# A change to a kernel

A Trainium2 kernel in raw Bass. Each change is traced through the code before it is run; then its result is given, and at the end why.

## The inputs

From the reference program:

~~~python
kernel_name = 'mk_conv_attn_hybrid_d2_conv_nhwc512_r4_eaf68a'
~~~

The reference program's inputs, by name, type and shape:

~~~text
x: float32 [16, 16, 16, 128]
L0_conv_w_qkv: float32 [1536, 128]
L0_conv_pos_embedding: float32 [15, 15]
L0_conv_w_out: float32 [128, 512]
L0_conv_b_out: float32 [128]
L1_attn_w_qkv: float32 [128, 384]
L1_attn_b_qkv: float32 [384]
L1_attn_w_out: float32 [128, 128]
L1_attn_b_out: float32 [128]
L1_ffn_router_w: float32 [8, 128]
L1_ffn_router_b: float32 [8]
L1_ffn_fc1_w: float32 [8, 512, 128]
L1_ffn_fc1_b: float32 [8, 512]
L1_ffn_fc2_w: float32 [8, 128, 256]
L1_ffn_fc2_b: float32 [8, 128]
~~~

## The kernel

This version passes the check below. Parts that the changes do not touch are left out, as marked.

~~~python
import numpy as np
import concourse.bass as bass
from concourse import mybir
from contextlib import ExitStack
B, C = 16, 128
TOK = 256
NTOK = B * TOK
H0, D0 = 16, 32
NCH = H0 * D0 // 128
WIN = 64
NWIN = TOK // WIN
H1, D1 = 8, 16
# ... lines 13 to 15 left out
E, HID, TOPK = 8, 256, 2
NFC = E * HID // 128
GRP = 512
NGRP = NTOK // GRP
PBUFS = 4
AU, BU = 4, 8
GU = 10
SCALE0 = D0 ** -0.5
SCALE1 = C ** -0.5
EPS = 1e-5
LOOP_FROM, LOOP_TO = 4, 14
# ... lines 27 to 32 stand in the diff
    def cols(self, width):
        return bass.ds(self.j * width, width)
def wait(eng, sem, value):
    if isinstance(value, int) and value <= 0:
        return
    eng.wait_ge(sem, value)
# ... lines 39 to 62 left out
def hybrid_kernel(nc, x_tok, x_ch, w0, wo0, bo0, pos, mask, ident_d, gmat_d, sel_d, iota_d,
# ... lines 64 to 67 left out
    with ctx:
        def sb(name, shape, dt=f32):
            return ctx.enter_context(nc.sbuf_tensor(name, shape, dt))
# ... lines 71 to 74 left out
        ident = sb("ident", [128, 128])
# ... lines 76 to 88 left out
        rws = sb("rws", [C, E])
        rbs = sb("rbs", [128, 2, E])
        xch = sb("xch", [C, NTOK])
        res2 = xch
        tnx = sb("tnx", [C, NTOK])
        logit = sb("logit", [128, 2 * B, E])
# ... lines 95 to 100 stand in the diff
            kbd0 = [sf(f"kbd0_{p}", [128, NCH, 4, TOK]) for p in range(2)]
            q0 = sf("q0", [128, 2, NCH, TOK])
            v0 = sf("v0", [128, 2, NWIN, H0 // 2, 2, D0])
        f1s = sb("f1s", [C, 2 * NFC * 128])
        f1h = sb("f1h", [C, 2 * NFC * 128], f32r)
        f2s = sb("f2s", [128, NFC, C])
        f1l = sb("f1l", [C, 2 * NFC * 128], f32r)
# ... lines 108 to 110 left out
        def sa_(name, shape, dt=f32):
            return attention.enter_context(nc.sbuf_tensor(name, shape, dt))
# ... lines 113 to 118 left out
        gst = sa_("gst", [C, B, 6])
        gmv = sa_("gmv", [C, B, 2])
# ... lines 121 to 126 stand in the diff
        kst0 = sa_("kst0", [128, NCH, TOK])
        o0 = sa_("o0", [128, NCH, TOK])
        w0s = o0[:, :, :].rearrange("p a b -> p (a b)")
        xt = sa_("xt", [128, 2, 2, C])
# ... lines 131 to 148 stand in the diff
        rca = sa_("rca", [128, 2, 8])
# ... lines 150 to 156 left out
        sel = sb("sel", [128, E, 128], f32r)
        f2bst = sb("f2bst", [128, C], f32r)
        mx8 = sb("mx8", [128, 2 * B, 8])
        ix8 = sb("ix8", [128, 2 * B, 8], u32)
        ixf = sb("ixf", [128, 2 * B, 8])
        rdel = sb("rdel", [128, 2 * B, 1])
        rexp = sb("rexp", [128, 2 * B, 1])
        rden = sb("rden", [128, 2 * B, 1])
        wt1 = sb("wt1", [128, 2 * B, 1])
        wt2 = sb("wt2", [128, 2 * B, 1])
        cwa = sb("cwa", [128, 2 * B, E])
        cwb = sb("cwb", [128, 2 * B, E])
        cws = sb("cws", [128, 2 * B, E])
        cwt = sb("cwt", [128, NTOK], f32r)
        tgh, tgl = [sb("tgh0", [C, GRP], f32r)], [sb("tgl0", [C, GRP], f32r)]
        sels = sb("sels", [128, E, 128])
# ... lines 173 to 185 left out
        pG, pM, pSA, pSB, pTA, pTB, pOA, pOB = (bank(n) for n in ("pG", "pM", "pSA", "pSB", "pTA", "pTB", "pOA", "pOB"))
# ... lines 187 to 192 left out
        d_f1, d_f2, d_f = sem("d_f1"), sem("d_f2"), sem("d_f")
        d_sel = sem("d_sel")
# ... lines 195 to 200 left out
        g_mm, g_ev = sem("g_mm"), sem("g_ev")
        k0_dma = [sem("k0_dma0"), sem("k0_dma1")]
        sa_mm, sa_add, sa_max, sa_sub, sa_exp, sa_sum, sa_rcp, sa_nrm = (
            sem(n) for n in ("sa_mm", "sa_add", "sa_max", "sa_sub", "sa_exp", "sa_sum", "sa_rcp", "sa_nrm"))
        ta_mm, ta_ev, oa_mm, oa_ev = (sem(n) for n in ("ta_mm", "ta_ev", "oa_mm", "oa_ev"))
        sb_mm, sb_max, sb_exp, sb_rcp, sb_nrm = (sem(n) for n in ("sb_mm", "sb_max", "sb_exp", "sb_rcp", "sb_nrm"))
        tb_mm, tb_ev, ob_mm, ob_ev = (sem(n) for n in ("tb_mm", "tb_ev", "ob_mm", "ob_ev"))
# ... lines 208 to 212 left out
        m_v, m_vev, m_tb, m_ctr, r_ctr = (sem(n) for n in ("m_v", "m_vev", "m_tb", "m_ctr", "r_ctr"))
        r_o, r_t, r_st, r_ag, r_eps, r_pow, r_tn, r_T, r_f, r_x, r_lg, r_lgev = (
            sem(n) for n in ("r_o", "r_t", "r_st", "r_ag", "r_eps", "r_pow", "r_tn", "r_T", "r_f", "r_x",
                             "r_lg", "r_lgev"))
        c_f1h, c_f1l, c_tgh, c_tgl, c_sel, c_b2z, c_b2h, c_b2l, c_cwz, c_f2h, c_f2l = (
            sem(n) for n in ("c_f1h", "c_f1l", "c_tgh", "c_tgl", "c_sel", "c_b2z", "c_b2h", "c_b2l", "c_cwz", "c_f2h", "c_f2l"))
        q_max, q_ix, q_ixf, q_d, q_exp, q_den, q_w1, q_w2, q_a, q_b, q_am, q_bm, q_cw = (
            sem(n) for n in ("q_max", "q_ix", "q_ixf", "q_d", "q_exp", "q_den", "q_w1", "q_w2", "q_a", "q_b",
                             "q_am", "q_bm", "q_cw"))
        ct_mm, ct_hi, ct_lo = sem("ct_mm"), sem("ct_hi"), sem("ct_lo")
        e_cw, e_h1, e_h2, e_sil, e_gat, e_act, e_ahi, e_alo, e_y = (
            sem(n) for n in ("e_cw", "e_h1", "e_h2", "e_sil", "e_gat", "e_act", "e_ahi", "e_alo", "e_y"))
        y_ev, y_T, y_add = sem("y_ev"), sem("y_T"), sem("y_add")
# ... lines 226 to 231 left out
        def peeled(i):
            return [Image(i + lag, (i + lag) // 2, (i + lag) % 2) if 0 <= i + lag < B else None for lag in LAGS]
        def looped(it, p):
            first = LOOP_FROM + p
            return [Image(it * 2 + (first + lag), it + (first + lag) // 2, (first + lag) % 2) for lag in LAGS]
        def pipeline(eng, iteration, after=None):
            for i in range(-2, LOOP_FROM):
                iteration(*peeled(i))
                if after is not None:
                    after(i)
# ... lines 242 to 251 stand in the diff
            with eng.Fori(0, (NGRP - 4) // 2) as it:
                for p in range(2):
                    group(it * 2 + (3 + p), it + (3 + p) // 2, (3 + p) % 2, True)
            group(NGRP - 1, (NGRP - 1) // 2, (NGRP - 1) % 2, True)
            group(NGRP, NGRP // 2, NGRP % 2, False)
        def pieces(c):
            e, hc = c // 2, c % 2
# ... lines 259 to 264 stand in the diff
            return J.j * GU + use - (1 if isinstance(J.j, int) and J.j < 2 else 0)
# ... lines 266 to 268 left out
        def _(sp):
# ... lines 270 to 289 left out
            sp.dma_start(rws[:, :], rw).then_inc(d_c1, 16)
            sp.dma_start(rbs[:, :, :], rb.partition_broadcast(128)).then_inc(d_c1, 16)
            sp.dma_start(f1bs[:, :], f1b).then_inc(d_f, 16)
            sp.dma_start(f2bs[0:E, :], f2b).then_inc(d_f, 16)
# ... lines 294 to 300 stand in the diff
                    wait(sp, g_ev, G.j * GU + (chunk_use(NCH - 1) + 1))
                    if isinstance(G.j, int) and G.j < 2:
                        sp.wait_ge(z_kv[G.j], 1)
                    for h in range(4):
                        sp.dma_start(kbd0[G.par][32 * h:32 * h + 32, :, h, :],
                                     kst0[32 * h:32 * h + 32, :, :]).then_inc(k0_dma[G.par], 16)
                if A is not None:
                    sp.dma_start(xt[:, A.par, :, :],
                                 xt_v[:, bass.ds(A.j, 1), :, :].rearrange("p b s c -> p (b s) c"))\
                      .then_inc(xt_dma[A.par], 16)
                if M is not None:
                    wait(sp, m_klo, M.j + 1)
                    if isinstance(M.j, int) and M.j < 2:
                        sp.wait_ge(z_k1, M.j + 1)
                    for h in range(8):
                        rows = slice(D1 * h, D1 * h + D1)
                        sp.dma_start(kbd1[M.par][rows, :, :, h % 4, :].bitcast(f32), kst1[rows, :, :, :].bitcast(f32))\
                          .then_inc(k1_dma[M.par], 16)
            def after(i):
                if i == B - 1:
                    sp.wait_ge(sa_mm, (B - 1) * AU)
                    sp.dma_start(f1s[:, :], f1).then_inc(d_f1, 16)
                if i == B:
                    sp.wait_ge(sa_mm, B * AU)
                    sp.dma_start(f2s[:, :, :], f2.rearrange("p (j d) -> p j d", d=C)).then_inc(d_f2, 16)
                    sp.wait_ge(m_v, B)
                    sp.dma_start(sels[:, :, :], sel_d.rearrange("p (e c) -> p e c", e=E)).then_inc(d_sel, 16)
# ... lines 328 to 335 left out
        def _(pool):
            pool.memset(half[:, :], -0.5).then_inc(z_half, 1)
            pool.wait_ge(z_half, 1)
            def group_roots(part):
                t = slice(GN_PARTS[part].start, GN_PARTS[part].stop)
                pool.wait_ge(gn_eps, part + 1)
# ... lines 342 to 348 stand in the diff
                    pool.memset(kbd0[0][:, :, :, :], 0.0)
# ... lines 350 to 356 stand in the diff
                        pool.wait_ge(xt_dma[M.par], M.half * 16 + 16)
                        pool.tensor_tensor(xt[:, M.par, :, :], xt[:, M.par, :, :], bo0s[:, :, :],
                                           ALU.add).then_inc(m_xb, 1)
# ... lines 360 to 398 left out
                    if X is not None and n == 0:
# ... lines 400 to 403 left out
                        pool.wait_ge(x_c, X.j + 1)
                        pool.tensor_tensor(xns[:, :], xns[:, :], grs[:, X.cols(1)].to_broadcast([C, TOK]),
                                           ALU.mult).then_inc(x_s, 1)
                    if X is not None and n == 4:
# ... lines 408 to 422 stand in the diff
                        wait(pool, e_y, g * 16 + (c - 5))
                        pool.tensor_tensor(actl[:, k % 4, :], act[:, k % 4, :], acth[:, k % 4, :].bitcast(f32),
                                           ALU.subtract).then_inc(e_alo, 1)
            ffn(pool, group)
        @block.scalar
        def _(a):
# ... lines 429 to 431 left out
            a.wait_ge(d_w0, 16)
# ... lines 433 to 439 stand in the diff
                        if n == 0:
                            wait(a, k0_dma[(G.par + 1) % 2],
                                 (G.half + G.par) * 64 if not isinstance(G.j, int) or G.j > 0 else 0)
                        a.activation(kst0[:, n, :], projection(G, chunk_use(n))[:, 0:TOK], ACT.Copy).then_inc(g_ev, 1)
                    else:
                        wait(a, sa_mm, (G.j - 1) * AU)
                        if isinstance(G.j, int) and G.j < 2:
# ... lines 447 to 453 stand in the diff
                        a.activation(v1[:, Bm.par, :, :], pM[:, :].rearrange("p (a b) -> p a b", a=2),
                                     ACT.Copy).then_inc(m_vev, 1)
                    for J, pr in values_made(G, A, n):
                        a.wait_ge(g_mm, J.j * GU + (value_use(pr) + 1))
# ... lines 458 to 460 left out
                        for w in range(2):
                            for half_ in range(2):
                                last = a.activation(
# ... lines 464 to 509 left out
                    if A is not None and n % 2 == 1:
                        u = n // 2
                        a.wait_ge(sa_sub, A.j * AU + (u + 1))
                        a.activation(pa[:, u % 2, :, :], pa[:, u % 2, :, :], ACT.Exp).then_inc(sa_exp, 1)
# ... lines 514 to 521 stand in the diff
                        wait(a, sb_rcp, Bm.j * BU + (n + 1 - PBUFS))
                        wait(a, tb_mm, Bm.j * BU + (n + 1 - PBUFS))
                        for qc in range(2):
                            last = a.activation(pb[:, b, qc, :], (pSB, pSA)[n % 2][:, qc * TOK:(qc + 1) * TOK], ACT.Exp,
# ... lines 526 to 529 left out
                    for J, k in steps_back(Bm, R, n, 2):
                        wait(a, tb_mm, J.j * BU + (k + 1))
                        wait(a, ob_mm, J.j * BU + (k - 1))
                        a.activation(ptb[:, k % 2, :, :], pTB[:, :].rearrange("p (a b) -> p a b", a=2),
                                     ACT.Copy).then_inc(tb_ev, 1)
                    if G is not None and n % 2 == 0:
                        keys_or_queries(n)
                    for J, u in turned(A, M, n):
# ... lines 538 to 551 stand in the diff
                    a.activation(w1s[:, 0:QK1], w1s[:, 0:QK1], ACT.Copy, scale=SCALE1).then_inc(c_w1s, 1)
# ... lines 553 to 582 stand in the diff
                for c in range(16 if main else 5):
# ... lines 584 to 589 left out
                    if (main and c >= 2) or (c < 2 and not first):
# ... lines 591 to 593 left out
                        a.activation(acth[:, k % 4, :], act[:, k % 4, :], ACT.Copy).then_inc(e_ahi, 1)
# ... lines 595 to 602 stand in the diff
                        a.activation(yt[:, :], (pOA, pOB)[1 - par][:, :], ACT.Copy).then_inc(y_ev, 1)
                    if c == 8 and main and not (isinstance(g, int) and g == NGRP - 1):
                        wait(a, e_h2, g * 16)
                        a.activation(tgh[1 - par][:, :], tnx[:, bass.ds(g * GRP + GRP, GRP)],
# ... lines 607 to 609 left out
        def _(v):
# ... lines 611 to 644 left out
            for pr in range(2):
                for ky in range(8):
                    last = v.tensor_tensor(bias0[:, pr, :, ky], posr[:, :, 7 - ky], masks[:, pr, :, ky], ALU.add)
            last.then_inc(c_bias, 1)
# ... lines 649 to 665 stand in the diff
                        for g in range(2):
                            last = v.scalar_tensor_tensor(kst1[:, 1, g, :], pM[:, g * TOK:(g + 1) * TOK],
                                                          bk1s[:, g:g + 1], kst1[:, 0, g, :].bitcast(f32),
                                                          ALU.add, ALU.subtract)
                        last.then_inc(m_klo, 1)
                    if M is not None and n == 7:
                        v.wait_ge(m_qhi, M.j + 1)
                        for g in range(2):
                            last = v.scalar_tensor_tensor(q1[64:, M.par, g, :], pM[64:, g * TOK:(g + 1) * TOK],
                                                          bq1x[64:, g:g + 1], q1[64:, M.par, g, :].bitcast(f32),
                                                          ALU.add, ALU.subtract)
                        last.then_inc(m_qlo, 1)
# ... lines 678 to 684 stand in the diff
                        v.wait_ge(m_xb, M.j + 1)
                        wait(v, m_tb, M.j)
                        v.tensor_tensor(t1[:, :, :], pM[:, 0:TOK].rearrange("p (s c) -> p s c", s=2),
                                        xt[:, M.par, :, :], ALU.add).then_inc(m_t, 1)
                        v.wait_ge(m_t, M.j + 1)
                        for s in range(2):
                            last = v.bn_stats(st1[:, s, :], t1[:, s, :])
# ... lines 692 to 740 left out
                    if R is not None and n == 5:
                        v.wait_ge(r_t, R.j + 1)
                        for s in range(2):
                            last = v.bn_stats(st2[:, s, :], t2[:, s, :])
                        last.then_inc(r_st, 1)
                        v.wait_ge(r_st, R.j + 1)
                        v.tensor_scalar(res2[:, R.cols(TOK)], t2[:, :, :].rearrange("p s c -> p (s c)"),
                                        1.0, None, ALU.mult)
                        for s in range(2):
                            last = v.bn_aggr(mv2[:, s, :], st2[:, s, :])
# ... lines 751 to 820 stand in the diff
                    if main:
# ... lines 822 to 826 left out
                    if (main and c > 0) or (c == 0 and not first):
# ... lines 828 to 831 left out
                        v.tensor_tensor(act[:, k % 4, :], gat[:, k % 4, :], (pG, pM)[(k // 2) % 2][:, :],
                                        ALU.mult).then_inc(e_act, 1)
                    if first and c in (1, 3):
                        h = slice((c // 2) * NFC // 2, (c // 2 + 1) * NFC // 2)
# ... lines 836 to 843 stand in the diff
                            v.wait_ge(y_dma[1 - par], (gh - 1 + par) * 16)
                        v.tensor_tensor(yo[:, 1 - par, :], (pOA, pOB)[1 - par][:, :],
                                        res2[:, bass.ds(g * GRP - GRP, GRP)], ALU.add).then_inc(y_add, 1)
                    if c == 9 and main and not (isinstance(g, int) and g == NGRP - 1):
# ... lines 848 to 852 left out
        def _(pe):
# ... lines 854 to 857 left out
            def group_means(part):
                images = GN_PARTS[part]
                pe.wait_ge(gn_e2, part + 1)
                pe.matmul(pOB[:, 2 * images.start:2 * images.stop], gmat[:, :],
                          gmv[:, images.start:images.stop, :].rearrange("p b t -> p (b t)"),
# ... lines 863 to 869 stand in the diff
                        if isinstance(G.j, int) and G.j == 0:
                            pe.wait_ge(c_w0l, 1)
                        if isinstance(G.j, int) and G.j == 1:
                            pe.wait_ge(gn_cp, 1)
                            group_means(1)
                    wait(pe, g_ev, projection_read(G, chunk_use(n)))
# ... lines 876 to 882 stand in the diff
                            pe.wait_ge(k1_dma[Bm.par], Bm.half * 128 + 128)
                        wait(pe, sb_exp, Bm.j * BU + (n - 1))
                        if A is not None and n % 2 == 1:
                            pe.wait_ge(sa_add, A.j * AU + (n // 2 + 1))
                        for qc in range(2):
                            for part in range(2):
                                mm = pe.matmul((pSB, pSA)[n % 2][:, qc * TOK:(qc + 1) * TOK],
# ... lines 890 to 960 left out
                    if M is not None and n == 2:
# ... lines 962 to 966 left out
                        for s in range(2):
                            for c in range(NCH):
                                mm = pe.matmul(pM[:, s * C:(s + 1) * C], o0[:, c, s * 128:(s + 1) * 128],
                                               wo0s[:, c, :], start=(c == 0), stop=(c == NCH - 1))
                        mm.then_inc(m_o, 1)
                    if R is not None and n == 4:
                        pe.wait_ge(ob_ev, R.j + 1)
                        if A is not None:
                            pe.wait_ge(oa_ev, A.j * AU + 1)
                        else:
                            pe.wait_ge(oa_ev, B * AU)
# ... lines 978 to 984 stand in the diff
                        pe.wait_ge(m_tn, M.j + 1)
                        for s in range(2):
                            mm = pe.transpose(pM[:, s * 128:(s + 1) * 128], tn1[:, s, :], ident[:, :])
# ... lines 988 to 1000 left out
                    if M is not None and n == 7:
                        pe.wait_ge(m_qlo, M.j + 1)
                        for s in range(2):
                            mm = split_product(pM[:, s * TOK:(s + 1) * TOK], t1h[:, s * 128:(s + 1) * 128],
                                               t1l[:, s * 128:(s + 1) * 128], w1h[:, 2 * QK1:], w1l[:, 2 * QK1:])
                        mm.then_inc(m_v, 1)
                    if R is not None and n == 6:
                        pe.wait_ge(r_tn, R.j + 1)
# ... lines 1009 to 1015 stand in the diff
                        if Bm is not None:
# ... lines 1017 to 1024 stand in the diff
                        pr = n // NCH
                        if isinstance(G.j, int) and G.j == 0:
                            pe.wait_ge(c_wvl, 1)
# ... lines 1028 to 1052 stand in the diff
                    if main:
                        if c % 2 == 0:
# ... lines 1055 to 1070 left out
                    if (main and c >= 4) or (c < 4 and not first):
                        k = (c - 4) % 16
                        y = (pOA, pOB)[par if c >= 4 else 1 - par]
                        pe.wait_ge(e_alo, g * 16 + (c - 3))
                        if first and k in (0, 8):
# ... lines 1076 to 1094 stand in the diff
                            mm = pe.transpose((pOA, pOB)[1 - par][:, s * 128:(s + 1) * 128],
                                              yt[:, s * 128:(s + 1) * 128], ident[:, :])
                        mm.then_inc(y_T, 1)
# ... lines 1098 to 1116 left out
    sel = np.zeros((128, E, 128), np.float32)
    for e in range(E):
        sel[[e, 32 + e], e, :] = 1.0
    iota = np.tile(np.arange(E, dtype=np.float32), (128, 1))
# ... lines 1121 to 1162 left out
~~~

## The check

Each version is built for the chip and then run in the instruction-level simulator with its race detector on. The run must end, and the outputs must be finite and agree with the reference within bounds. A version can fail by a data race, a semaphore race, a deadlock, NaN or inf, wrong values, a read of memory that it has not written, or a refusal by the build. The simulator fills memory that was never written with NaN and refuses most reads of bytes that still belong to an earlier tile.

## Change 1, to the kernel above

~~~diff
--- before.py
+++ after.py
@@ -27,6 +27,7 @@
 C0_DMAS, C1_DMAS, F_DMAS = 3 * 16, 8 * 16, 5 * 16
 GN_FIRST = B // 4
 EARLY = 12
+LAST_STEPS = 3
 class Image:
     def __init__(self, j, half, par):
         self.j, self.half, self.par = j, half, par
@@ -95,6 +96,11 @@
         f1bs = sb("f1bs", [128, 2 * NFC])
         f2bs = sb("f2bs", [128, C])
         iota = sb("iota", [128, E])
+        o1 = sb("o1", [128, 2, TOK])
+        t1b = sb("t1b", [128, 2, 2, C])
+        t2 = sb("t2", [128, 2, C])
+        st2, mv2, rs2, tn2 = sb("st2", [128, 2, 6]), sb("mv2", [128, 2, 2]), sb("rs2", [128, 2]), sb("tn2", [128, 2, C])
+        t2f = sb("t2f", [C, TOK])
         with ExitStack() as first:
             def sf(name, shape):
                 return first.enter_context(nc.sbuf_tensor(name, shape, f32))
@@ -121,6 +127,7 @@
         gsum = sa_("gsum", [C, B, 2])
         gsq = sa_("gsq", [C, B])
         grs = sa_("grs", [C, B])
+        st1, mv1, rs1, tn1 = sa_("st1", [128, 2, 6]), sa_("mv1", [128, 2, 2]), sa_("rs1", [128, 2]), sa_("tn1", [128, 2, C])
         xns = sa_("xns", [C, TOK])
         xnh = sa_("xnh", [C, 2, TOK], f32r)
         xnl = sa_("xnl", [C, 2, TOK], f32r)
@@ -131,18 +138,10 @@
         t1 = sa_("t1", [128, 2, C])
         t1h = sa_("t1h", [C, TOK], f32r)
         t1l = sa_("t1l", [C, TOK], f32r)
-        t1b = sa_("t1b", [128, 2, 2, C])
-        t2 = sa_("t2", [128, 2, C])
-        st1, st2 = sa_("st1", [128, 2, 6]), sa_("st2", [128, 2, 6])
-        mv1, mv2 = sa_("mv1", [128, 2, 2]), sa_("mv2", [128, 2, 2])
-        tn1, tn2 = sa_("tn1", [128, 2, C]), sa_("tn2", [128, 2, C])
-        rs1, rs2 = sa_("rs1", [128, 2]), sa_("rs2", [128, 2])
-        t2f = sa_("t2f", [C, TOK])
         q1 = sa_("q1", [128, 2, 2, TOK], f32r)
         kst1 = sa_("kst1", [128, 2, 2, TOK], f32r)
         kbd1 = [sa_(f"kbd1_{p}", [128, 2, 2, 4, TOK], f32r) for p in range(2)]
         v1 = sa_("v1", [128, 2, 2, H1 * PAD1])
-        o1 = sa_("o1", [128, 2, TOK])
         pa = sa_("pa", [128, 2, 8, WIN])
         mxa = sa_("mxa", [128, 2, 8])
         sma = sa_("sma", [128, 2, 8])
@@ -242,10 +241,20 @@
             with eng.Fori(0, (LOOP_TO - LOOP_FROM) // 2) as it:
                 for p in range(2):
                     iteration(*looped(it, p))
-            for i in range(LOOP_TO, B + 4):
+            for i in range(LOOP_TO, B + 2):
                 iteration(*peeled(i))
                 if after is not None:
                     after(i)
+            iteration(*peeled(B + 2), steps=range(LAST_STEPS))
+        def beside(iteration, c):
+            if c < 8 - LAST_STEPS:
+                iteration(*peeled(B + 2), steps=range(LAST_STEPS + c, LAST_STEPS + c + 1))
+            elif c < 10 - LAST_STEPS:
+                iteration(*peeled(B + 3), steps=(range(0, 2), range(2, 3))[c - (8 - LAST_STEPS)])
+        def draining(A, M, Bm):
+            if A is None and M is not None and M.j == B - 1:
+                return 0
+            return 1 if M is None and Bm is not None else None
         def ffn(eng, group):
             for g in range(3):
                 group(g, g // 2, g % 2, True)
@@ -259,6 +268,10 @@
             return (e * 4 + hc, e * 4 + 2 + hc)
         def tiles(part):
             return slice(0, 2 * EARLY) if part == 0 else slice(2 * EARLY, 2 * B)
+        def last_bank(M, Bm):
+            return pOB if M is None and Bm is None else pOA
+        def logit_bank(R):
+            return pOB if R is None else pM
         def projection(J, use):
             return pM if isinstance(J.j, int) and J.j < 2 and use % 2 else pG
         def projection_read(J, use):
@@ -294,7 +307,7 @@
             sp.dma_start(f2bs[32:32 + E, :], f2b).then_inc(d_f, 16)
             sp.dma_start(f2bs[64:64 + E, :], f2b).then_inc(d_f, 16)
             sp.dma_start(iota[:, :], iota_d).then_inc(d_f, 16)
-            def iteration(X, G, A, M, Bm, R, L):
+            def iteration(X, G, A, M, Bm, R, L, steps=range(8)):
                 if A is not None:
                     wait(sp, m_t, A.j - 1)
                 if G is not None:
@@ -342,7 +355,7 @@
                 pool.tensor_tensor(grs[:, t], gsq[:, t], half[:, t], ALU.pow).then_inc(gn_pow, 1)
                 pool.wait_ge(gn_pow, part + 1)
             group_roots(0)
-            def iteration(X, G, A, M, Bm, R, L):
+            def iteration(X, G, A, M, Bm, R, L, steps=range(8)):
                 if X is not None and isinstance(X.j, int) and X.j == GN_FIRST:
                     group_roots(1)
                 if X is not None and isinstance(X.j, int) and X.j == 1:
@@ -350,7 +363,7 @@
                     pool.memset(v0[:, 0, :, :, :, :], 0.0).then_inc(z_kv[0], 1)
                 if X is not None and isinstance(X.j, int) and X.j in (2, 3):
                     pool.memset(kbd1[X.par][:, :, :, :, :].bitcast(f32), 0.0).then_inc(z_k1, 1)
-                for n in range(8):
+                for n in steps:
                     if n == 0 and M is not None:
                         if isinstance(M.j, int) and M.j == 0:
                             pool.wait_ge(d_c0, C0_DMAS)
@@ -408,15 +421,17 @@
                         pool.wait_ge(x_h, X.j + 1)
                         pool.tensor_tensor(xnl[:, X.par, :], xns[:, :], xnh[:, X.par, :].bitcast(f32),
                                            ALU.subtract).then_inc(x_l, 1)
-            def after(i):
-                if i == B:
-                    pool.wait_ge(m_v, B)
-                    pool.memset(cwt[:, :].bitcast(f32), 0.0).then_inc(c_cwz, 1)
-            pipeline(pool, iteration, after)
-            pool.wait_ge(r_lgev, B)
+                    if draining(A, M, Bm) == 1 and n < 4:
+                        pool.wait_ge(m_v, B)
+                        w = slice(n * NTOK // 4, (n + 1) * NTOK // 4)
+                        pool.memset(cwt[:, w].bitcast(f32), 0.0).then_inc(c_cwz, 1)
+            pipeline(pool, iteration)
+            pool.wait_ge(ob_mm, B * BU)
             def group(g, gh, par, main):
                 first = isinstance(g, int) and g == 0
                 for c in range(16 if main else 2):
+                    if first:
+                        beside(iteration, c)
                     if c >= 2 or not first:
                         k = (c - 2) % 16
                         pool.wait_ge(e_ahi, g * 16 + (c - 1))
@@ -433,7 +448,15 @@
             a.activation(w0h[:, :], w0s, ACT.Copy).then_inc(c_w0h, 1)
             a.wait_ge(d_wv, 16)
             a.activation(wvh[:, :], wvs, ACT.Copy).then_inc(c_wvh, 1)
-            def iteration(X, G, A, M, Bm, R, L):
+            def choice_exponentials(part):
+                a.wait_ge(q_d, part + 1)
+                t = tiles(part)
+                a.activation(rexp[:, t, :], rdel[:, t, :], ACT.Exp).then_inc(q_exp, 1)
+            def weights_high(g, bank):
+                a.wait_ge(ct_mm, g + 1)
+                a.activation(cwt[0:E, g * GRP:(g + 1) * GRP], bank[0:E, :], ACT.Copy)
+                a.activation(cwt[64:64 + E, g * GRP:(g + 1) * GRP], bank[0:E, :], ACT.Copy).then_inc(ct_hi, 1)
+            def iteration(X, G, A, M, Bm, R, L, steps=range(8)):
                 def keys_or_queries(n):
                     a.wait_ge(g_mm, G.j * GU + (chunk_use(n) + 1))
                     if n < NCH:
@@ -447,7 +470,7 @@
                             a.wait_ge((c_wvl, c_w1l)[G.j], 1)
                         a.activation(q0[:, G.par, n - NCH, :], projection(G, chunk_use(n))[:, 0:TOK], ACT.Copy,
                                      scale=SCALE0).then_inc(g_ev, 1)
-                for n in range(8):
+                for n in steps:
                     if Bm is not None and n == 0:
                         a.wait_ge(m_v, Bm.j + 1)
                         wait(a, ob_mm, (Bm.j - 1) * BU)
@@ -514,8 +537,8 @@
                     if R is not None and n == 7:
                         a.wait_ge(r_T, R.j + 1)
                         wait(a, r_lg, R.j)
-                        a.activation(t2f[:, :], pOA[:, 0:TOK], ACT.Copy).then_inc(r_f, 1)
-                        a.activation(tnx[:, R.cols(TOK)], pOA[:, 0:TOK], ACT.Copy).then_inc(r_x, 1)
+                        a.activation(t2f[:, :], last_bank(M, Bm)[:, 0:TOK], ACT.Copy).then_inc(r_f, 1)
+                        a.activation(tnx[:, R.cols(TOK)], last_bank(M, Bm)[:, 0:TOK], ACT.Copy).then_inc(r_x, 1)
                     if Bm is not None:
                         b = n % PBUFS
                         wait(a, sb_max, Bm.j * BU + (n + 1))
@@ -538,14 +561,30 @@
                         wait(a, ta_mm, J.j * AU + (u + 1))
                         wait(a, oa_mm, J.j * AU + (u - 1))
                         a.activation(pta[:, u % 2, :], pTA[:, :], ACT.Copy).then_inc(ta_ev, 1)
-            def choice_exponentials(part):
-                a.wait_ge(q_d, part + 1)
-                t = tiles(part)
-                a.activation(rexp[:, t, :], rdel[:, t, :], ACT.Exp).then_inc(q_exp, 1)
-            def weights_high(g, bank):
-                a.wait_ge(ct_mm, g + 1)
-                a.activation(cwt[0:E, g * GRP:(g + 1) * GRP], bank[0:E, :], ACT.Copy)
-                a.activation(cwt[64:64 + E, g * GRP:(g + 1) * GRP], bank[0:E, :], ACT.Copy).then_inc(ct_hi, 1)
+                    if draining(A, M, Bm) == 0 and n % 2 == 0:
+                        a.wait_ge(sa_mm, B * AU)
+                        a.wait_ge(d_f1, 16)
+                        w = slice(n // 2 * NFC * 64, (n // 2 + 1) * NFC * 64)
+                        a.activation(f1h[:, w], f1s[:, w], ACT.Copy).then_inc(c_f1h, 1)
+                    if draining(A, M, Bm) == 0 and n == 5:
+                        choice_exponentials(0)
+                    if draining(A, M, Bm) == 1 and n == 1:
+                        a.wait_ge(m_v, B)
+                        a.wait_ge(r_x, 2)
+                        a.activation(tgh[0][:, :], tnx[:, 0:GRP], ACT.Copy).then_inc(c_tgh, 1)
+                    if draining(A, M, Bm) == 1 and n == 3:
+                        a.wait_ge(c_b2z, 1)
+                        a.wait_ge(d_f, F_DMAS)
+                        for r in range(3):
+                            last = a.activation(f2bst[32 * r:32 * r + E, :], f2bs[32 * r:32 * r + E, :], ACT.Copy)
+                        last.then_inc(c_b2h, 1)
+                    if draining(A, M, Bm) == 1 and n == 5:
+                        a.wait_ge(d_sel, 16)
+                        a.activation(sel[:, :, :], sels[:, :, :], ACT.Copy).then_inc(c_sel, 1)
+                    if draining(A, M, Bm) == 1 and n == 6:
+                        a.wait_ge(c_cwz, 4)
+                        for g in range(2):
+                            weights_high(g, (pG, pTA)[g])
             def after(i):
                 if i == -1:
                     a.wait_ge(d_c1, C1_DMAS)
@@ -553,30 +592,8 @@
                     a.wait_ge(c_w1s, 1)
                     a.activation(w1h[:, :], w1s, ACT.Copy).then_inc(c_w1h, 1)
                     a.activation(bq1x[:, :], bq1s[:, :], ACT.Copy, scale=SCALE1).then_inc(c_bq, 1)
-                if i == B:
-                    a.wait_ge(m_v, B)
-                    a.wait_ge(d_f1, 16)
-                    for q in range(4):
-                        w = 2 * NFC * 128 // 4
-                        a.activation(f1h[:, q * w:(q + 1) * w], f1s[:, q * w:(q + 1) * w], ACT.Copy).then_inc(c_f1h, 1)
-                    a.wait_ge(r_x, 2)
-                    a.activation(tgh[0][:, :], tnx[:, 0:GRP], ACT.Copy).then_inc(c_tgh, 1)
-                    a.wait_ge(c_b2z, 1)
-                    a.wait_ge(d_f, F_DMAS)
-                    for r in range(3):
-                        last = a.activation(f2bst[32 * r:32 * r + E, :], f2bs[32 * r:32 * r + E, :], ACT.Copy)
-                    last.then_inc(c_b2h, 1)
-                if i == B + 1:
-                    choice_exponentials(0)
-                    a.wait_ge(d_sel, 16)
-                    a.activation(sel[:, :, :], sels[:, :, :], ACT.Copy).then_inc(c_sel, 1)
-                if i == B + 2:
-                    a.wait_ge(c_cwz, 1)
-                    for g in range(EARLY // 2):
-                        weights_high(g, (pG, pTA)[g % 2])
             pipeline(a, iteration, after)
-            a.wait_ge(r_lgev, B)
-            choice_exponentials(1)
+            a.wait_ge(ob_mm, B * BU)
             a.wait_ge(d_f2, 16)
             def group(g, gh, par, main):
                 first = isinstance(g, int) and g == 0
@@ -595,8 +612,12 @@
                     if first and c < 2:
                         h = slice(c * NFC // 2, (c + 1) * NFC // 2)
                         a.activation(f2h[:, h, :], f2s[:, h, :], ACT.Copy).then_inc(c_f2h, 1)
-                    if first and c in (9, 13):
-                        weights_high(EARLY // 2 + (c - 9) // 4, pOB)
+                    if first:
+                        beside(iteration, c)
+                    if first and c == 8:
+                        choice_exponentials(1)
+                    if isinstance(g, int) and g < 3 and c in (9, 12):
+                        weights_high(2 + 2 * g + (c - 9) // 3, (pOA, pOB)[1 - par])
                     if c == 4 and not first:
                         a.wait_ge(e_y, g * 16)
                         wait(a, y_T, g - 1)
@@ -649,17 +670,57 @@
             statistics(GN_PARTS[1], 2)
             v.memset(kbd0[1][:, :, :, :], 0.0)
             v.memset(v0[:, 1, :, :, :, :], 0.0).then_inc(z_kv[1], 1)
-            def iteration(X, G, A, M, Bm, R, L):
+            def best_two(part):
+                t, n = tiles(part), part + 1
+                for k in range(t.start, t.stop):
+                    last = v.max(mx8[:, k, :], logit[:, k, :])
+                last.then_inc(q_max, 1)
+                v.wait_ge(q_max, n)
+                v.tensor_tensor(rdel[:, t, :], mx8[:, t, 1:2], mx8[:, t, 0:1], ALU.subtract).then_inc(q_d, 1)
+            def best_experts(part):
+                t, n = tiles(part), part + 1
+                for k in range(t.start, t.stop):
+                    last = v.max_index(ix8[:, k, :], mx8[:, k, :], logit[:, k, :])
+                last.then_inc(q_ix, 1)
+                v.wait_ge(q_ix, n)
+                v.tensor_copy(ixf[:, t, :], ix8[:, t, :]).then_inc(q_ixf, 1)
+            def expert_weights(part):
+                t, n = tiles(part), part + 1
+                full = [128, t.stop - t.start, E]
+                v.wait_ge(q_exp, n)
+                v.tensor_scalar(rden[:, t, :], rexp[:, t, :], 1.0, None, ALU.add).then_inc(q_den, 1)
+                v.wait_ge(q_ixf, n)
+                v.tensor_tensor(cwa[:, t, :], iota[:, :].unsqueeze(1).to_broadcast(full),
+                                ixf[:, t, 0:1].to_broadcast(full), ALU.is_equal).then_inc(q_a, 1)
+                v.wait_ge(q_den, n)
+                v.reciprocal(wt1[:, t, :], rden[:, t, :]).then_inc(q_w1, 1)
+                v.tensor_tensor(cwb[:, t, :], iota[:, :].unsqueeze(1).to_broadcast(full),
+                                ixf[:, t, 1:2].to_broadcast(full), ALU.is_equal).then_inc(q_b, 1)
+                v.wait_ge(q_w1, n)
+                v.tensor_tensor(wt2[:, t, :], rexp[:, t, :], wt1[:, t, :], ALU.mult).then_inc(q_w2, 1)
+                v.wait_ge(q_a, n)
+                v.tensor_tensor(cwa[:, t, :], cwa[:, t, :], wt1[:, t, :].to_broadcast(full), ALU.mult).then_inc(q_am, 1)
+                v.wait_ge(q_b, n)
+                v.wait_ge(q_w2, n)
+                v.tensor_tensor(cwb[:, t, :], cwb[:, t, :], wt2[:, t, :].to_broadcast(full), ALU.mult).then_inc(q_bm, 1)
+                v.wait_ge(q_am, n)
+                v.wait_ge(q_bm, n)
+                v.tensor_tensor(cws[:, t, :], cwa[:, t, :], cwb[:, t, :], ALU.add).then_inc(q_cw, 1)
+            def weights_low(g, bank):
+                v.wait_ge(ct_hi, g + 1)
+                v.tensor_tensor(cwt[32:32 + E, g * GRP:(g + 1) * GRP], bank[0:E, :],
+                                cwt[0:E, g * GRP:(g + 1) * GRP].bitcast(f32), ALU.subtract).then_inc(ct_lo, 1)
+            def iteration(X, G, A, M, Bm, R, L, steps=range(8)):
                 def reciprocal_b(n):
                     b = n % PBUFS
                     v.wait_ge(sb_exp, Bm.j * BU + (n + 1))
                     wait(v, sb_nrm, Bm.j * BU + (n + 1 - PBUFS))
                     v.reciprocal(rcb[:, b, :], smb[:, b, :]).then_inc(sb_rcp, 1)
-                for n in range(8):
+                for n in steps:
                     if L is not None and n == 2:
                         v.wait_ge(r_lg, L.j + 1)
                         v.tensor_tensor(logit[:, bass.ds(L.j * 2, 2), :],
-                                        pM[:, 0:2 * E].rearrange("p (s e) -> p s e", s=2), rbs[:, :, :],
+                                        logit_bank(R)[:, 0:2 * E].rearrange("p (s e) -> p s e", s=2), rbs[:, :, :],
                                         ALU.add).then_inc(r_lgev, 1)
                     if M is not None and n == 6:
                         v.wait_ge(m_khi, M.j + 1)
@@ -678,7 +739,7 @@
                     if R is not None and n == 5:
                         v.wait_ge(r_o, R.j + 1)
                         v.wait_ge(m_tb, R.j + 1)
-                        v.tensor_tensor(t2[:, :, :], pOA[:, 0:TOK].rearrange("p (s c) -> p s c", s=2),
+                        v.tensor_tensor(t2[:, :, :], last_bank(M, Bm)[:, 0:TOK].rearrange("p (s c) -> p s c", s=2),
                                         t1b[:, R.par, :, :], ALU.add).then_inc(r_t, 1)
                     if M is not None and n == 3:
                         v.wait_ge(m_o, M.j + 1)
@@ -751,70 +812,42 @@
                         last.then_inc(r_ag, 1)
                         v.wait_ge(r_ag, R.j + 1)
                         v.tensor_scalar(rs2[:, :], mv2[:, :, 1], EPS, None, ALU.add).then_inc(r_eps, 1)
-            def choose(part):
-                t, n = tiles(part), part + 1
-                full = [128, t.stop - t.start, E]
-                for k in range(t.start, t.stop):
-                    last = v.max(mx8[:, k, :], logit[:, k, :])
-                last.then_inc(q_max, 1)
-                v.wait_ge(q_max, n)
-                v.tensor_tensor(rdel[:, t, :], mx8[:, t, 1:2], mx8[:, t, 0:1], ALU.subtract).then_inc(q_d, 1)
-                for k in range(t.start, t.stop):
-                    last = v.max_index(ix8[:, k, :], mx8[:, k, :], logit[:, k, :])
-                last.then_inc(q_ix, 1)
-                v.wait_ge(q_ix, n)
-                v.tensor_copy(ixf[:, t, :], ix8[:, t, :]).then_inc(q_ixf, 1)
-                v.wait_ge(q_exp, n)
-                v.tensor_scalar(rden[:, t, :], rexp[:, t, :], 1.0, None, ALU.add).then_inc(q_den, 1)
-                v.wait_ge(q_ixf, n)
-                v.tensor_tensor(cwa[:, t, :], iota[:, :].unsqueeze(1).to_broadcast(full),
-                                ixf[:, t, 0:1].to_broadcast(full), ALU.is_equal).then_inc(q_a, 1)
-                v.wait_ge(q_den, n)
-                v.reciprocal(wt1[:, t, :], rden[:, t, :]).then_inc(q_w1, 1)
-                v.tensor_tensor(cwb[:, t, :], iota[:, :].unsqueeze(1).to_broadcast(full),
-                                ixf[:, t, 1:2].to_broadcast(full), ALU.is_equal).then_inc(q_b, 1)
-                v.wait_ge(q_w1, n)
-                v.tensor_tensor(wt2[:, t, :], rexp[:, t, :], wt1[:, t, :], ALU.mult).then_inc(q_w2, 1)
-                v.wait_ge(q_a, n)
-                v.tensor_tensor(cwa[:, t, :], cwa[:, t, :], wt1[:, t, :].to_broadcast(full), ALU.mult).then_inc(q_am, 1)
-                v.wait_ge(q_b, n)
-                v.wait_ge(q_w2, n)
-                v.tensor_tensor(cwb[:, t, :], cwb[:, t, :], wt2[:, t, :].to_broadcast(full), ALU.mult).then_inc(q_bm, 1)
-                v.wait_ge(q_am, n)
-                v.wait_ge(q_bm, n)
-                v.tensor_tensor(cws[:, t, :], cwa[:, t, :], cwb[:, t, :], ALU.add).then_inc(q_cw, 1)
-            def weights_low(g, bank):
-                v.wait_ge(ct_hi, g + 1)
-                v.tensor_tensor(cwt[32:32 + E, g * GRP:(g + 1) * GRP], bank[0:E, :],
-                                cwt[0:E, g * GRP:(g + 1) * GRP].bitcast(f32), ALU.subtract).then_inc(ct_lo, 1)
+                    if draining(A, M, Bm) == 0 and n == 2:
+                        v.wait_ge(g_mm, B * GU)
+                        v.wait_ge(r_lgev, EARLY)
+                        best_two(0)
+                    if draining(A, M, Bm) == 0 and n == 4:
+                        best_experts(0)
+                    if draining(A, M, Bm) == 0 and n == 6:
+                        v.wait_ge(d_f, F_DMAS)
+                        expert_weights(0)
+                    if (draining(A, M, Bm) == 0 and n in (3, 5, 7)) or (draining(A, M, Bm) == 1 and n == 0):
+                        v.wait_ge(oa_mm, B * AU)
+                        q = (n - 3) // 2 if n else 3
+                        v.wait_ge(c_f1h, q + 1)
+                        w = slice(q * NFC * 64, (q + 1) * NFC * 64)
+                        v.tensor_tensor(f1l[:, w], f1s[:, w], f1h[:, w].bitcast(f32), ALU.subtract).then_inc(c_f1l, 1)
+                    if draining(A, M, Bm) == 1 and n == 1:
+                        v.wait_ge(m_v, B)
+                        v.memset(f2bst[:, :].bitcast(f32), 0.0).then_inc(c_b2z, 1)
+                    if draining(A, M, Bm) == 1 and n == 2:
+                        v.wait_ge(c_tgh, 1)
+                        v.tensor_tensor(tgl[0][:, :], tnx[:, 0:GRP], tgh[0][:, :].bitcast(f32),
+                                        ALU.subtract).then_inc(c_tgl, 1)
+                    if draining(A, M, Bm) == 1 and n == 4:
+                        v.wait_ge(c_b2h, 1)
+                        v.tensor_tensor(f2bst[64:64 + E, :], f2bs[64:64 + E, :], f2bst[64:64 + E, :].bitcast(f32),
+                                        ALU.subtract).then_inc(c_b2l, 1)
+                    if draining(A, M, Bm) == 1 and n == 7:
+                        for g in range(2):
+                            weights_low(g, (pG, pTA)[g])
             def after(i):
                 if i == -1:
                     v.wait_ge(c_w1h, 1)
                     v.tensor_tensor(w1l[:, :], w1s, w1h[:, :].bitcast(f32), ALU.subtract).then_inc(c_w1l, 1)
                     group_variance(GN_PARTS[1], 2)
-                if i == B:
-                    v.wait_ge(m_v, B)
-                    v.memset(f2bst[:, :].bitcast(f32), 0.0).then_inc(c_b2z, 1)
-                    w = 2 * NFC * 128 // 4
-                    for q in range(4):
-                        v.wait_ge(c_f1h, q + 1)
-                        v.tensor_tensor(f1l[:, q * w:(q + 1) * w], f1s[:, q * w:(q + 1) * w],
-                                        f1h[:, q * w:(q + 1) * w].bitcast(f32), ALU.subtract).then_inc(c_f1l, 1)
-                    v.wait_ge(c_tgh, 1)
-                    v.tensor_tensor(tgl[0][:, :], tnx[:, 0:GRP], tgh[0][:, :].bitcast(f32),
-                                    ALU.subtract).then_inc(c_tgl, 1)
-                    v.wait_ge(c_b2h, 1)
-                    v.tensor_tensor(f2bst[64:64 + E, :], f2bs[64:64 + E, :], f2bst[64:64 + E, :].bitcast(f32),
-                                    ALU.subtract).then_inc(c_b2l, 1)
-                if i == B + 1:
-                    v.wait_ge(r_lgev, EARLY)
-                    choose(0)
-                if i == B + 2:
-                    for g in range(EARLY // 2):
-                        weights_low(g, (pG, pTA)[g % 2])
             pipeline(v, iteration, after)
-            v.wait_ge(r_lgev, B)
-            choose(1)
+            v.wait_ge(ob_mm, B * BU)
             def group(g, gh, par, main):
                 first = isinstance(g, int) and g == 0
                 for c in range(16 if main else 7):
@@ -836,8 +869,13 @@
                         v.wait_ge(c_f2h, c // 2 + 1)
                         v.tensor_tensor(f2l[:, h, :], f2s[:, h, :], f2h[:, h, :].bitcast(f32),
                                         ALU.subtract).then_inc(c_f2l, 1)
-                    if first and c in (10, 14):
-                        weights_low(EARLY // 2 + (c - 10) // 4, pOB)
+                    if first:
+                        beside(iteration, c)
+                    if first and c in (7, 8, 9):
+                        v.wait_ge(r_lgev, B)
+                        (best_two, best_experts, expert_weights)[c - 7](1)
+                    if isinstance(g, int) and g < 3 and c in (10, 13):
+                        weights_low(2 + 2 * g + (c - 10) // 3, (pOA, pOB)[1 - par])
                     if c == 6 and not first:
                         v.wait_ge(y_T, g)
                         if not (isinstance(g, int) and g < 3):
@@ -863,7 +901,11 @@
                           start=True, stop=True).then_inc(gn_mm, 1)
             pe.wait_ge(d_gm, 16)
             group_means(0)
-            def iteration(X, G, A, M, Bm, R, L):
+            def turn_weights(g, bank):
+                for s in range(GRP // 128):
+                    mm = pe.transpose(bank[0:E, s * 128:(s + 1) * 128], cws[:, g * 4 + s, :], ident[:, :])
+                mm.then_inc(ct_mm, 1)
+            def iteration(X, G, A, M, Bm, R, L, steps=range(8)):
                 def keys_or_queries(n):
                     if n == 0:
                         pe.wait_ge(x_l, G.j + 1)
@@ -876,7 +918,7 @@
                     c = NCH + n if n < NCH else n - NCH
                     split_product(projection(G, chunk_use(n))[:, 0:TOK], w0h[:, c * 128:(c + 1) * 128], w0l[:, c * 128:(c + 1) * 128],
                                   xnh[:, G.par, :], xnl[:, G.par, :]).then_inc(g_mm, 1)
-                for n in range(8):
+                for n in steps:
                     if Bm is not None:
                         if n == 0:
                             pe.wait_ge(m_qlo, Bm.j + 1)
@@ -978,7 +1020,7 @@
                             pe.wait_ge(r_x, R.j)
                         for s in range(2):
                             for g in range(2):
-                                mm = pe.matmul(pOA[:, s * C:(s + 1) * C], o1[:, g, s * 128:(s + 1) * 128],
+                                mm = pe.matmul(last_bank(M, Bm)[:, s * C:(s + 1) * C], o1[:, g, s * 128:(s + 1) * 128],
                                                wo1s[:, g, :], start=(g == 0), stop=(g == 1))
                         mm.then_inc(r_o, 1)
                     if M is not None and n == 4:
@@ -1009,7 +1051,7 @@
                         if A is not None:
                             pe.wait_ge(oa_ev, A.j * AU + 2)
                         for s in range(2):
-                            mm = pe.transpose(pOA[:, s * 128:(s + 1) * 128], tn2[:, s, :], ident[:, :])
+                            mm = pe.transpose(last_bank(M, Bm)[:, s * 128:(s + 1) * 128], tn2[:, s, :], ident[:, :])
                         mm.then_inc(r_T, 1)
                     if L is not None and n == 1:
                         pe.wait_ge(r_f, L.j + 1)
@@ -1017,8 +1059,9 @@
                             pe.wait_ge(m_vev, Bm.j + 1)
                         else:
                             wait(pe, r_lgev, L.j)
+                            wait(pe, r_x, L.j + 1)
                         for s in range(2):
-                            mm = pe.matmul(pM[:, s * E:(s + 1) * E], t2f[:, s * 128:(s + 1) * 128], rws[:, :],
+                            mm = pe.matmul(logit_bank(R)[:, s * E:(s + 1) * E], t2f[:, s * 128:(s + 1) * 128], rws[:, :],
                                            start=True, stop=True)
                         mm.then_inc(r_lg, 1)
                     if G is not None and n % NCH == NCH - 1:
@@ -1028,25 +1071,19 @@
                         pe.wait_ge(g_ev, projection_read(G, value_use(pr)))
                         split_product(projection(G, value_use(pr))[:, :], xnh[:, G.par, pr * 128:(pr + 1) * 128],
                                       xnl[:, G.par, pr * 128:(pr + 1) * 128], wvh[:, :], wvl[:, :]).then_inc(g_mm, 1)
-            def turn_weights(g, bank):
-                for s in range(GRP // 128):
-                    mm = pe.transpose(bank[0:E, s * 128:(s + 1) * 128], cws[:, g * 4 + s, :], ident[:, :])
-                mm.then_inc(ct_mm, 1)
-            def after(i):
-                if i == B + 2:
-                    pe.wait_ge(q_cw, 1)
-                    pe.wait_ge(g_ev, B * GU)
-                    pe.wait_ge(ta_ev, B * AU)
-                    for g in range(EARLY // 2):
-                        if g >= 2:
-                            pe.wait_ge(ct_lo, g - 1)
-                        turn_weights(g, (pG, pTA)[g % 2])
-            pipeline(pe, iteration, after)
-            pe.wait_ge(r_lgev, B)
+                    if draining(A, M, Bm) == 1 and n == 5:
+                        pe.wait_ge(q_cw, 1)
+                        pe.wait_ge(g_ev, B * GU)
+                        pe.wait_ge(ta_ev, B * AU)
+                        for g in range(2):
+                            turn_weights(g, (pG, pTA)[g])
+            pipeline(pe, iteration)
+            pe.wait_ge(r_lgev, B - 1)
+            pe.wait_ge(r_x, B - 1)
             pe.wait_ge(c_tgl, 1)
             pe.wait_ge(c_b2l, 1)
             pe.wait_ge(c_sel, 1)
-            pe.wait_ge(ct_lo, EARLY // 2)
+            pe.wait_ge(ct_lo, 2)
             def group(g, gh, par, main):
                 first = isinstance(g, int) and g == 0
                 for c in range(16 if main else 6):
@@ -1076,19 +1113,24 @@
                             pe.wait_ge(c_f2l, k // 8 + 1)
                         if k == 0:
                             wait(pe, y_add, g - 1)
-                            if isinstance(g, int) and g == 1:
-                                pe.wait_ge(ct_lo, NGRP)
+                            pe.wait_ge(ct_lo, 2 + 2 * g if isinstance(g, int) and g < 3 else NGRP)
                             pe.matmul(y[:, :], f2bst[:, :], cwt[:, bass.ds(g * GRP, GRP)], start=True, stop=False)
                         pe.matmul(y[:, :], f2h[:, k, :], acth[:, k % 4, :], start=False, stop=False)
                         pe.matmul(y[:, :], f2l[:, k, :], acth[:, k % 4, :], start=False, stop=False)
                         pe.matmul(y[:, :], f2h[:, k, :], actl[:, k % 4, :], start=False, stop=(k == 15))\
                             .then_inc(e_y, 1)
-                    if first and c in (8, 12):
-                        if c == 8:
+                    if first:
+                        beside(iteration, c)
+                    if isinstance(g, int) and g < 3 and c in (8, 11):
+                        if g:
+                            pe.wait_ge(y_add, g)
+                        else:
+                            pe.wait_ge(r_lgev, B)
+                        if g == 2:
                             pe.wait_ge(q_cw, 2)
-                        else:
-                            pe.wait_ge(ct_lo, EARLY // 2 + 1)
-                        turn_weights(EARLY // 2 + (c - 8) // 4, pOB)
+                        if c == 11:
+                            pe.wait_ge(ct_lo, 3 + 2 * g)
+                        turn_weights(2 + 2 * g + (c - 8) // 3, (pOA, pOB)[1 - par])
                     if c == 5 and not first:
                         pe.wait_ge(y_ev, g)
                         for s in range(GRP // 128):
~~~

### Trace

1. Diff inventory, in order.
- `LAST_STEPS = 3`. `o1`, `t1b`, `t2`, `st2`, `mv2`, `rs2`, `tn2`, `t2f` move from the attention stack to permanent space. `st1`, `mv1`, `rs1`, `tn1` move earlier inside it.
- `pipeline` ends at B+2, steps 0..2. `beside` issues the remaining steps inside group 0. `draining` marks two iterations.
- `last_bank` and `logit_bank` select pOB late.
- SP: only the signature changes.
- Pool: the `cwt` memset becomes four quarters, and the loop-end wait becomes `ob_mm`.
- Scalar: `f1h`, `tgh`, `f2bst`, `sel`, `rexp` and `weights_high` move into steps. Groups 2..7 go to FFN groups 0..2.
- Vector: `choose` is split in three, and `f1l`, `tgl`, `f2bst` and `weights_low` move.
- PE: `turn_weights` moves, the waits before the FFN shrink, and `ct_lo` is waited per group.

2. Iteration numbers. `LAGS` is left out. The printed waits (`sa_mm, B * AU` after i == B, `m_v, B` after i == B) fit lags 2,1,0,-1,-2,-3,-4. Then i=16 has M15, Bm14, R13, L12, so `draining` gives 0. i=17 has Bm15, R14, L13 and gives 1. i=18 has R15, L14, and i=19 only L15. In the warm-up M and Bm are both None, and in the loop A and M are objects, so both give None.

3. Are all steps still issued? i=18: steps 0,1,2 in `pipeline`, then c=0..4 gives 3..7. c=5 gives steps 0,1 of i=19 and c=6 gives step 2. L15 acts at n=1 (PE) and n=2 (Vector), so nothing printed is lost.

4. f1 buffers. `first` holds kbd0 2x16 KiB, q0 8 KiB, v0 16 KiB. The later names overlay them: f1s on kbd0[0], f1h on kbd0[1], f2s on q0, f1l on v0. The f1s DMA waits `sa_mm` 60, so image 14 is done with kbd0[0]. Scalar waits `sa_mm` 64 before f1h. Vector waits `oa_mm, B * AU` before f1l. Each overlay is covered. Counts: Scalar at n=0,2,4,6 raises `c_f1h` 1..4; Vector at n=3,5,7 and then n=0 wants 1,2,3,4. Each increment is issued earlier in Scalar order.

5. Does the earlier routing work overwrite weights in use? At i=16, M15 still reads w1h at n=7. After sel 4 KiB and f2bst 0.5 KiB, mx8 through cws occupy about 4.5 to 11.1 KiB of the attention area. Vector waits `g_mm, B * GU` first, which frees projection weights. Lines 113 to 118 are left out, so the exact neighbour cannot be confirmed. The wait fits w0h, w0l, wvh and wvl lying there. `rexp` follows through `q_d`. cwt, f2bst and tgh are written only after `m_v, B`, and sels likewise; sel follows through `d_sel`.

6. Routing chain. At i=16 n=2, L12 is already added, so `r_lgev` reaches 13 against 12 wanted. `best_two(0)` raises `q_d`, Scalar n=5 raises `q_exp`, and Vector n=6 uses it; `ixf` comes from n=4. At i=17 n=5 PE waits `q_cw` 1, `g_ev` 160, `ta_ev` 64 and writes pG and pTA, whose last readers are those evacuations. Scalar n=6 waits `c_cwz` 4 from Pool n=0..3, and Vector n=7 waits `ct_hi`. No backward dependency appears.

7. Is `f2bst` circular? Vector n=1 zeroes, Scalar n=3 copies, Vector n=4 subtracts. `tgh` at Scalar n=1 precedes `tgl` at Vector n=2. Both move forward.

8. Banks at FFN start. y of group 0 accumulates in pOA. Its last reader is R14's Scalar copy, and PE waits `r_x, B - 1`. pM's last logits are L14, covered by `r_lgev, B - 1`; pG and pTA by `ct_lo, 2`. R15 at i=18 uses pOB: n=4 waits `ob_ev` 16, Vector n=5 waits `r_o`, PE n=6 waits `r_tn`, Scalar n=7 waits `r_T`. L15 then overwrites pOB. Do both Scalar reads precede it? `r_f, L.j + 1` and the added `wait(pe, r_x, L.j + 1)` both demand 16. `turn_weights(2, pOB)` waits `r_lgev, B`, so it follows the last logit read.

9. Are attention buffers alive when FFN storage overwrites them? Scalar, Vector and Pool wait `ob_mm, B * BU` = 128. Every o product has then finished reading ptb and v1, and its transposes have read pb. R15 afterwards needs o1, t1b, t2, st2, mv2, rs2, tn2 and t2f, exactly the permanent names. The visible `steps_back(Bm, R, n, 2)` leaves residue at n=0,1, and the product one step later falls at n=2, inside `LAST_STEPS`. That product line is left out.

10. Deadlock in group 0? PE c=1 issues r_o, Vector c=2 consumes it, PE c=3 waits `r_tn`, Scalar c=4 waits `r_T`, PE c=5 waits `r_f`, Vector c=6 waits `r_lg`. Before its c=3 wait PE has already issued that trip's FFN products, which Vector c=3 needs. Pool runs `beside` before its `e_ahi` wait, and at c=2 it wants only 1. PE c=4 wants `e_alo` 1 from Pool c=2. No edge points to a later slot, and the same-slot ones, such as PE's `r_tn` wait at c=3 on Pool's c=3, form no cycle.

11. Later routing. g=0: PE c=8 turns group 2, Scalar c=9, Vector c=10 raises `ct_lo` to 3, PE c=11 waits 3 and turns group 3, then Scalar c=12 and Vector c=13 make 4. g=1 uses pOA after `y_add` 1, which Vector issues at c=6. g=2 uses pOB after `y_add` 2 and `q_cw` 2, which Vector raised at c=9 of g=0.

12. Could y meet a turned bank? At k=0 PE waits `ct_lo` 4 for g=1, 6 for g=2, 8 for g=3, so the bank's weight reads are over. The same waits cover cwt readers at the start of a group: g=2 needs 3 after 4 was met, g=4 needs 5 after 8. Groups 0 and 1 have 2 at entry.

13. Start flags: every new bank use is a full transpose or a product with `start=True`, closed before the bank's next use. The Trainium skill states that a `first_mm` clears bits over the whole bank in its quadrants. No y group is open in the same bank: in g=0 y is in pOA while pOB serves R15, L15 and the weights.

14. Space: the attention side only trades places. The FFN side grows by about 7 KiB, and its total cannot be formed from the printed lines.

15. Weighing: the riskiest new access is L15's logits into pOB against Scalar's `tnx` copy, closed by the added `r_x` wait. Next is mx8..cws at i=16, covered by `g_mm` subject to the unseen layout. No certain fault was found, and a pass is forecast.

Verdict before the run: it passes the check (chance of passing: 79 in 100).

### Result

The version passed the check.

## Why change 1 passed

A near version failed with a data race:

~~~text
PsumBankConflict: PSUM bank conflict (core 0): PE WRITE(pOB) and the earlier DVE READ(pOB) both use PSUM bank 7, partitions 0-31, and nothing orders them: the earlier instruction is DVE instruction #1027 and engine PE is only synchronized with DVE instructions through #1026.
Prior Instruction I-4691 : DVE TensorTensor wait:S[r_lg]>=16 out=[dt.float32@logit_set+240:[[256, 128], [1, 16]]] in=[dt.float32@pOB_set:[[512, 128], [1, 16]], dt.float32@rbs_set:[[16, 128], [1, 16]]] op=AluOpType.add  update:S[r_lgev]++1
[cut]
~~~

From that version to this one:

~~~diff
--- before.py
+++ after.py
@@ -1125,4 +1125,6 @@
                         if g:
                             pe.wait_ge(y_add, g)
+                        else:
+                            pe.wait_ge(r_lgev, B)
                         if g == 2:
                             pe.wait_ge(q_cw, 2)
~~~

The weakest place is bank `pOB` in group 0. `beside` runs the last routing product there, because `logit_bank(R)` returns `pOB` once `R is None`. Vector reads it at c=6 with `logit_bank(R)[:, 0:2 * E]` and raises `r_lgev` to 16. At c=8 PE writes the same bank with `turn_weights(2, pOB)`, since g=0 selects `(pOA, pOB)[1 - par]`.

The line that orders them is `pe.wait_ge(r_lgev, B)` in the `else` branch. The other waits do not reach that read: before the FFN PE waits for `r_lgev` only up to `B - 1`, at c=8 `y_add` is waited only `if g`, and the `e_act` 6 and `e_gat` 7 that PE waits for at c=8 are raised by Vector instructions ahead of the read.

The near version lacks exactly this `else`. Its message names DVE reading `pOB` after `wait:S[r_lg]>=16`, writing `logit_set+240` (15*2*8, image 15) and raising `r_lgev`. PE is synchronised only through DVE instruction 1026, one short of 1027. The PE write is not identified further; it is likely the first transpose of `turn_weights` at c=8.

The deciding rule is in the message: two engines' accesses to one PSUM bank and partitions need an order. The Trainium skill agrees that an overlap of TensorE and VectorE on one bank and quadrant raises a hardware error. Whether the near version would overlap on a chip is not run.

The trace in hindsight. The forecast was right. Step 8 decided it: "`turn_weights(2, pOB)` waits `r_lgev, B`, so it follows the last logit read". The near run confirms that this wait is needed. Step 15 ranked another access in the same bank first, closed by `r_x`; no run shows what that wait prevents.

Step 2 is false in "In the warm-up M and Bm are both None": under its own lags i=1 has M0, and i=2 has M1 and Bm0. `draining` still gives None, because its first test needs A absent and its second needs M absent, and both are present there.

Step 2 inferred `LAGS`, step 5 guessed the layout behind lines 113 to 118, and step 9 rested on an unprinted product line. The pass settles the outcome of these doubts in the simulator, not the layout itself. Step 14's space total is settled as fitting.

To carry over. When a change runs the tail of one phase beside the next and reuses a PSUM bank, find the last read by another engine and check that the writer waits for that count or for one that implies it, here `B` and not `B - 1`.
